# A change to a kernel

A Trainium2 kernel in Tile for eight cores. Each change is traced through the code before it is run; then its result is given, and at the end why.

## The inputs

From the reference program:

~~~python
kernel_name = 'mk_xattn_seq_d1_seqx_r4_8f152c'
~~~

The reference program's inputs, by name, type and shape, before any split over the cores:

~~~text
x: bfloat16 [8, 512, 256]
ctx_1024: bfloat16 [8, 512, 256]
L0_xattn_scorer_logits: bfloat16 [1, 512]
L0_xattn_ln1_g: bfloat16 [256]
L0_xattn_ln1_b: bfloat16 [256]
L0_xattn_c_attn_w: bfloat16 [256, 768]
L0_xattn_c_attn_b: bfloat16 [768]
L0_xattn_attn_proj_w: bfloat16 [256, 256]
L0_xattn_attn_proj_b: bfloat16 [256]
L0_xattn_lnx_g: bfloat16 [256]
L0_xattn_lnx_b: bfloat16 [256]
L0_xattn_q_attn_w: bfloat16 [256, 256]
L0_xattn_q_attn_b: bfloat16 [256]
L0_xattn_x_kv_w: bfloat16 [256, 512]
L0_xattn_x_kv_b: bfloat16 [512]
L0_xattn_x_proj_w: bfloat16 [256, 256]
L0_xattn_x_proj_b: bfloat16 [256]
L0_xattn_ln2_g: bfloat16 [256]
L0_xattn_ln2_b: bfloat16 [256]
L0_xattn_fc_w: bfloat16 [256, 1024]
L0_xattn_fc_b: bfloat16 [1024]
L0_xattn_mlp_proj_w: bfloat16 [1024, 256]
L0_xattn_mlp_proj_b: bfloat16 [256]
~~~

## The kernel

This version passes the check below. Lines that stand in the diff are not repeated here, as marked.

~~~python
# ... lines 1 to 9 stand in the diff
def input_shard_spec():
    shard = (("core_a", "core_b", "hbm"), None, None)
    return {"x": shard, "ctx_1024": shard}
def kernel(tc, ins, outs):
    nc = tc.nc
    out = outs[0]
# ... lines 16 to 248 stand in the diff
                        pv[:, h, :],
                        lhsT=ptail[:, h, :],
                        rhs=va[a][:, i + 1, h, :],
                        start=False,
# ... lines 253 to 332 stand in the diff
~~~

## The check

Each version is built for the chip and then run in the instruction-level simulator with its race detector on. The run must end, and the outputs must be finite and agree with the reference within bounds. A version can fail by a data race, a semaphore race, a deadlock, NaN or inf, wrong values, a read of memory that it has not written, or a refusal by the build. The simulator fills memory that was never written with NaN and refuses most reads of bytes that still belong to an earlier tile. Tile gives a tile its slot at its first write; tiles of one tag take their slots in the order in which the code first writes them, while other ready work may be reordered; a deadlock over slots is found when the kernel is built.

## Change 1, to the kernel above

~~~diff
--- before.py
+++ after.py
@@ -1,9 +1,12 @@
 from concourse import mybir
+from concourse.ap import AP
 from concourse.masks import make_identity
 BF = mybir.dt.bfloat16
 F32 = mybir.dt.float32
+U32 = mybir.dt.uint32
 ACT = mybir.ActivationFunctionType
 OP = mybir.AluOpType
+ENG = mybir.EngineType
 NB = 4
 H = 256
 EPS = 1e-5
@@ -16,233 +19,456 @@
     w = {k.replace("L0_xattn_", ""): v for k, v in ins.items()}
     with (
         tc.sbuf_pool(name="const", bufs=1) as cp,
-        tc.sbuf_pool(name="work", bufs=2) as wp,
-        tc.sbuf_pool(name="probs", bufs=4) as pp,
+        tc.sbuf_pool(name="work", bufs=3) as wp,
+        tc.sbuf_pool(name="probs", bufs=5) as pp,
         tc.psum_pool(name="ps_sc", bufs=2) as psc,
         tc.psum_pool(name="ps_pv", bufs=2) as ppv,
         tc.psum_pool(name="ps_mm", bufs=2) as pmm,
+        tc.manual_schedule(engines={ENG.PE, ENG.Activation, ENG.DVE, ENG.Pool, ENG.SP}),
     ):
-        xs = cp.tile([128, NB, H], BF, name="xs")
-        cs = cp.tile([128, NB, H], BF, name="cs")
-        xv = ins["x"][0].rearrange("(b p) f -> p b f", p=128)
-        cv = ins["ctx_1024"][0].rearrange("(b p) f -> p b f", p=128)
-        def load_w(name, eng, kc=2):
-            ap = w[name]
-            t = cp.tile([128, kc, ap.shape[1]], BF, name="w_" + name)
-            eng.dma_start(out=t[:], in_=ap[:, :].rearrange("(c p) n -> p c n", p=128))
-            return t
-        rows = cp.tile([128, 128], BF, name="rows")
-        nc.gpsimd.memset(rows[:], 0.0)
-        col = {}
-        off = 0
-        def load_rows(name, eng, n):
-            nonlocal off
-            ap = w[name]
-            v = ap[0] if len(ap.shape) == 2 else ap[:]
-            eng.dma_start(out=rows[off : off + n, :], in_=v.rearrange("(c p) -> c p", p=128))
-            col[name] = off
-            off += n
-        nc.sync.dma_start(out=xs[:, 0, :], in_=xv[:, 0, :])
-        load_rows("ln1_g", nc.scalar, 2)
-        load_rows("ln1_b", nc.scalar, 2)
-        load_rows("c_attn_b", nc.scalar, 6)
-        w_c = load_w("c_attn_w", nc.sync)
-        nc.scalar.dma_start(out=xs[:, 1, :], in_=xv[:, 1, :])
-        nc.sync.dma_start(out=xs[:, 2:4, :], in_=xv[:, 2:4, :])
-        nc.sync.dma_start(out=cs[:], in_=cv)
-        w_kv = load_w("x_kv_w", nc.sync)
-        load_rows("x_kv_b", nc.sync, 4)
-        load_rows("q_attn_b", nc.sync, 2)
-        load_rows("scorer_logits", nc.sync, 4)
-        load_rows("lnx_g", nc.sync, 2)
-        load_rows("lnx_b", nc.sync, 2)
-        load_rows("ln2_g", nc.sync, 2)
-        load_rows("ln2_b", nc.sync, 2)
-        w_p = load_w("attn_proj_w", nc.sync)
-        w_q = load_w("q_attn_w", nc.sync)
-        w_xp = load_w("x_proj_w", nc.sync)
-        w_fc = load_w("fc_w", nc.sync)
-        w_ml = load_w("mlp_proj_w", nc.sync, kc=8)
-        ident = cp.tile([128, 128], BF, name="ident")
-        make_identity(nc, ident[:])
-        ones = cp.tile([128, 128], BF, name="ones")
-        nc.vector.memset(ones[:], 1.0)
-        brow = cp.tile([128, 5, H], BF, name="brow")
-        nc.gpsimd.memset(brow[:], 0.0)
-        bfc = cp.tile([128, 4 * H], BF, name="bfc")
-        nc.gpsimd.memset(bfc[:], 0.0)
-        for k, v in enumerate(
-            (
-                w["c_attn_b"][2 * H : 3 * H],
-                w["attn_proj_b"][:],
-                w["x_kv_b"][H : 2 * H],
-                w["x_proj_b"][:],
-                w["mlp_proj_b"][:],
-            )
-        ):
-            nc.gpsimd.dma_start(out=brow[0:1, k, :], in_=v.unsqueeze(0))
-        nc.gpsimd.dma_start(out=bfc[0:1, :], in_=w["fc_b"][:].unsqueeze(0))
-        maskk = cp.tile([128, 8, 128], BF, name="maskk")
-        nc.gpsimd.memset(maskk[:], 1.0)
-        nc.gpsimd.affine_select(
-            out=maskk[:], in_=maskk[:], pattern=[[-16, 8], [0, 128]], compare_op=OP.is_ge, fill=0.0, base=0, channel_multiplier=1
+        body(tc, nc, w, ins, out, cp, wp, pp, psc, ppv, pmm)
+def body(tc, nc, w, ins, out, cp, wp, pp, psc, ppv, pmm):
+    xs = cp.tile([128, NB, H], BF, name="xs")
+    cs = cp.tile([128, NB, H], BF, name="cs")
+    xv = ins["x"][0].rearrange("(b p) f -> p b f", p=128)
+    cv = ins["ctx_1024"][0].rearrange("(b p) f -> p b f", p=128)
+    def load_w(name, eng, kc=2):
+        ap = w[name]
+        t = cp.tile([128, kc, ap.shape[1]], BF, name="w_" + name)
+        eng.dma_start(out=t[:], in_=ap[:, :].rearrange("(c p) n -> p c n", p=128))
+        return t
+    def load_rows(t, at, name, eng, n):
+        ap = w[name]
+        v = ap[0] if len(ap.shape) == 2 else ap[:]
+        eng.dma_start(out=t[at : at + n, :], in_=v[0 : n * 128].rearrange("(c p) -> c p", p=128))
+    def load_bc(name, lo, eng):
+        t = cp.tile([128, H], BF, name=f"bc_{name}")
+        eng.dma_start(out=t[:], in_=w[name][lo : lo + H].partition_broadcast(128))
+        return t
+    rows_a = cp.tile([10, 128], BF, name="rows_a")
+    rows_b = cp.tile([16, 128], BF, name="rows_b")
+    nc.scalar.preload_act_table(ACT.Exp)
+    nc.sync.dma_start(out=xs[:, 0, :], in_=xv[:, 0, :])
+    load_rows(rows_a, 0, "ln1_g", nc.scalar, 2)
+    load_rows(rows_a, 2, "ln1_b", nc.scalar, 2)
+    load_rows(rows_a, 4, "c_attn_b", nc.scalar, 6)
+    w_c = load_w("c_attn_w", nc.sync)
+    nc.sync.dma_start(out=xs[:, 1:4, :], in_=xv[:, 1:4, :])
+    b_v1 = load_bc("c_attn_b", 2 * H, nc.scalar)
+    nc.sync.dma_start(out=cs[:], in_=cv)
+    w_kv = load_w("x_kv_w", nc.sync)
+    load_rows(rows_b, 0, "x_kv_b", nc.sync, 2)
+    load_rows(rows_b, 2, "scorer_logits", nc.sync, 4)
+    load_rows(rows_b, 6, "q_attn_b", nc.sync, 2)
+    load_rows(rows_b, 8, "lnx_g", nc.sync, 2)
+    load_rows(rows_b, 10, "lnx_b", nc.sync, 2)
+    load_rows(rows_b, 12, "ln2_g", nc.sync, 2)
+    load_rows(rows_b, 14, "ln2_b", nc.sync, 2)
+    b_p = load_bc("attn_proj_b", 0, nc.sync)
+    w_p = load_w("attn_proj_w", nc.sync)
+    w_q = load_w("q_attn_w", nc.sync)
+    b_v2 = load_bc("x_kv_b", H, nc.sync)
+    b_xp = load_bc("x_proj_b", 0, nc.sync)
+    b_ml = load_bc("mlp_proj_b", 0, nc.sync)
+    w_xp = load_w("x_proj_w", nc.sync)
+    bfc = cp.tile([128, 4 * H], BF, name="bfc")
+    fcb = cp.tile([1, 4 * H], BF, name="fcb")
+    nc.sync.dma_start(out=fcb[:], in_=w["fc_b"][:].unsqueeze(0))
+    w_fc = load_w("fc_w", nc.sync)
+    w_ml = load_w("mlp_proj_w", nc.sync, kc=8)
+    ident = cp.tile([128, 128], BF, name="ident")
+    make_identity(nc, ident[:])
+    m8 = cp.tile([128, 8], BF, name="m8")
+    nc.gpsimd.memset(m8[:], 1.0)
+    nc.gpsimd.affine_select(
+        out=m8[:], in_=m8[:], pattern=[[-16, 8]], compare_op=OP.is_ge, fill=0.0, base=0, channel_multiplier=1
+    )
+    nc.gpsimd.affine_select(
+        out=m8[:], in_=m8[:], pattern=[[16, 8]], compare_op=OP.is_ge, fill=0.0, base=15, channel_multiplier=-1
+    )
+    junk = cp.tile([128, 512], BF, name="junk")
+    nc.vector.memset(junk[:].bitcast(U32), 0)
+    ones = cp.tile([128, 128], BF, name="ones")
+    nc.vector.memset(ones[:], 1.0)
+    neghalf = cp.tile([128, 4], F32, name="neghalf")
+    nc.vector.memset(neghalf[:], -0.5)
+    nc.vector.memset(bfc[:].bitcast(U32), 0)
+    va = [cp.tile([128, NB, 16, 17], BF, name=f"va{a}") for a in range(2)]
+    nc.vector.memset(va[0][:, :, :, 16:17], 1.0)
+    km = [cp.tile([128, 16, 512], BF, name=f"km{a}") for a in range(2)]
+    warm = psc.tile([128, 1024], F32, name="sc")
+    for _ in range(9):
+        nc.tensor.matmul(warm[:, 0:512], lhsT=junk[:, 0:128], rhs=junk[:], start=True, stop=True)
+    cols_a = cp.tile([128, 10], F32, name="cols_a")
+    cols_b = cp.tile([128, 16], F32, name="cols_b")
+    colb_b = cp.tile([128, 16], BF, name="colb_b")
+    maskk = cp.tile([128, 8, 128], BF, name="maskk")
+    def ln_stats(src, ncol=1):
+        st = wp.tile([128, 6], F32, name="st")
+        nc.vector.bn_stats(st[:], src)
+        return st
+    st0 = ln_stats(xs[:, 0, :])
+    mvs = cp.tile([128, NB, 2], F32, name="mvs")
+    ves = cp.tile([128, NB], F32, name="ves")
+    rss = cp.tile([128, NB], F32, name="rss")
+    nc.vector.bn_aggr(mvs[:, 0, :], st0[:])
+    nc.vector.tensor_scalar(ves[:, 0:1], mvs[:, 0, 1:2], EPS, None, OP.add)
+    nc.gpsimd.tensor_tensor(out=rss[:, 0:1], in0=ves[:, 0:1], in1=neghalf[:, 0:1], op=OP.pow)
+    nc.vector.tensor_copy(maskk[:], m8[:].unsqueeze(2).broadcast_to([128, 8, 128]))
+    ps = pmm.tile([128, 10], BF, name="mm")
+    nc.tensor.transpose(ps[:], rows_a[:], ident[0:10, 0:10])
+    nc.scalar.copy(cols_a[:], ps[:])
+    def CA(k):
+        return cols_a[:, k : k + 1]
+    def CB(k):
+        return cols_b[:, k : k + 1]
+    xh = cp.tile([128, NB, H], BF, name="xh")
+    xT = cp.tile([128, 2, 512], BF, name="xT")
+    kT = [cp.tile([128, 2, 512], BF, name=f"kT{a}") for a in range(2)]
+    qT = [cp.tile([128, 2, 512], BF, name=f"qT{a}") for a in range(2)]
+    nc.vector.tensor_scalar(xh[:, 0, :], xs[:, 0, :], mvs[:, 0, 0:1], rss[:, 0:1], OP.subtract, OP.mult)
+    ps = pmm.tile([128, 2, 128], BF, name="mm")
+    for c in range(2):
+        nc.tensor.transpose(ps[:, c, :], xh[:, 0, c * 128 : (c + 1) * 128], ident[:])
+    nc.scalar.activation(xT[:, 0, 0:128], ps[:, 0, :], ACT.Identity, scale=CA(0), bias=CA(2))
+    nc.vector.tensor_scalar(xT[:, 1, 0:128], ps[:, 1, :], CA(1), CA(3), OP.mult, OP.add)
+    def mm_T(ps, wt, base, m, src, lo, n):
+        for c in range(2):
+            nc.tensor.matmul(
+                ps,
+                lhsT=wt[:, c, base + m * 128 : base + (m + 1) * 128],
+                rhs=src[:, c, lo : lo + n],
+                start=(c == 0),
+                stop=(c == 1),
+            )
+    psk = pmm.tile([128, 2, 128], F32, name="mm")
+    for m in range(2):
+        mm_T(psk[:, m, :], w_c, H, m, xT, 0, 128)
+    psq = pmm.tile([128, 2, 128], F32, name="mm")
+    for m in range(2):
+        mm_T(psq[:, m, :], w_c, 0, m, xT, 0, 128)
+    psv = ppv.tile([128, H], F32, name="pv")
+    for c in range(2):
+        nc.tensor.matmul(psv[:], lhsT=xT[:, c, 0:128], rhs=w_c[:, c, 2 * H : 3 * H], start=(c == 0), stop=(c == 1))
+    nc.vector.tensor_scalar(kT[0][:, 0, 0:128], psk[:, 0, :], CA(6), None, OP.add)
+    nc.scalar.activation(kT[0][:, 1, 0:128], psk[:, 1, :], ACT.Identity, bias=CA(7))
+    for c in range(2):
+        nc.scalar.activation(qT[0][:, c, 0:128], psq[:, c, :], ACT.Identity, bias=CA(4 + c))
+    for c in range(2):
+        nc.vector.tensor_tensor(
+            out=km[0][:, c * 8 : (c + 1) * 8, 0:128],
+            in0=kT[0][:, c : c + 1, 0:128].broadcast_to([128, 8, 128]),
+            in1=maskk[:],
+            op=OP.mult,
         )
-        nc.gpsimd.affine_select(
-            out=maskk[:], in_=maskk[:], pattern=[[16, 8], [0, 128]], compare_op=OP.is_ge, fill=0.0, base=15, channel_multiplier=-1
+    def v_evac(a, b, ps, bias):
+        nc.vector.tensor_tensor(
+            out=va[a][:, b, :, 0:16],
+            in0=ps.rearrange("p (h d) -> p h d", d=16),
+            in1=bias.rearrange("p (h d) -> p h d", d=16),
+            op=OP.add,
         )
-        neghalf = cp.tile([128, 1], F32, name="neghalf")
-        nc.vector.memset(neghalf[:], -0.5)
-        va = []
-        km = []
-        for a in range(2):
-            t = cp.tile([128, NB, 16, 17], BF, name=f"va{a}")
-            nc.gpsimd.memset(t[:], 1.0)
-            va.append(t)
-            km.append(cp.tile([128, 16, 512], BF, name=f"km{a}"))
-        cps = pmm.tile([128, 128], BF, name="mm")
-        nc.tensor.transpose(cps[:], rows[:], ident[:])
-        cols = cp.tile([128, 128], F32, name="cols")
-        nc.vector.tensor_copy(cols[:], cps[:])
-        def C(name, i):
-            k = col[name] + i
-            return cols[:, k : k + 1]
-        bbc = []
-        for k in range(5):
+    v_evac(0, 0, psv[:], b_v1[:])
+    def zero_km(a, lo, h0, h1):
+        v = km[a][:].bitcast(U32)
+        nc.gpsimd.memset(v[:, h0:h1, lo // 2 : 256], 0)
+    for q in range(4):
+        zero_km(0, 128, 4 * q, 4 * q + 4)
+    def expand_k(a, lo, n):
+        for c in range(2):
+            d = km[a][:, c * 8, lo : lo + n]
+            s = kT[a][:, c, lo : lo + n]
+            dp = d.ap[0][0]
+            sp = s.ap[0][0]
+            nc.sync.dma_start(
+                out=AP(d.tensor, d.offset, [[16 * dp + 512, 8], [dp, 16], [1, n]]),
+                in_=AP(s.tensor, s.offset, [[16 * sp, 8], [sp, 16], [1, n]]),
+            )
+    res = [[cp.tile([128, H], F32, name=f"r{s}_{i}") for i in range(NB)] for s in range(3)]
+    h1 = [cp.tile([128, H], F32, name=f"h1_{i}") for i in range(NB)]
+    h2 = [cp.tile([128, H], F32, name=f"h2_{i}") for i in range(NB)]
+    rall = cp.tile([128, 2, NB, 16], F32, name="rall")
+    oall = cp.tile([128, NB, H], BF, name="oall")
+    ptail = cp.tile([128, 16, 128], BF, name="ptail")
+    esc = cp.tile([128, NB], F32, name="esc")
+    bv2e = cp.tile([128, NB, H], F32, name="bv2e")
+    wq_s = cp.tile([128, 2, H], BF, name="wq_s")
+    wfc_s = cp.tile([128, 2, 4 * H], BF, name="wfc_s")
+    qb = cp.tile([128, 2], F32, name="qb")
+    def chain_qkv():
+        sts = []
+        for b in range(1, NB):
+            st = ln_stats(xs[:, b, :])
+            nc.vector.bn_aggr(mvs[:, b, :], st[:])
+        nc.vector.tensor_scalar(ves[:, 1:4], mvs[:, 1:4, 1], EPS, None, OP.add)
+        nc.gpsimd.tensor_tensor(out=rss[:, 1:4], in0=ves[:, 1:4], in1=neghalf[:, 1:4], op=OP.pow)
+        for b in range(1, NB):
+            nc.vector.tensor_scalar(
+                xh[:, b, :], xs[:, b, :], mvs[:, b, 0:1], rss[:, b : b + 1], OP.subtract, OP.mult
+            )
+        yield
+        ps = pmm.tile([128, 2, 384], BF, name="mm")
+        for b in range(1, NB):
+            for c in range(2):
+                nc.tensor.transpose(
+                    ps[:, c, (b - 1) * 128 : b * 128], xh[:, b, c * 128 : (c + 1) * 128], ident[:]
+                )
+        for c in range(2):
+            nc.vector.tensor_scalar(xT[:, c, 128:512], ps[:, c, :], CA(c), CA(2 + c), OP.mult, OP.add)
+        for m in range(2):
+            ps = pmm.tile([128, 384], F32, name="mm")
+            mm_T(ps[:], w_c, 0, m, xT, 128, 384)
+            nc.vector.tensor_scalar(qT[0][:, m, 128:512], ps[:], CA(4 + m), None, OP.add)
+        yield
+        for m in range(2):
+            ps = pmm.tile([128, 384], F32, name="mm")
+            mm_T(ps[:], w_c, H, m, xT, 128, 384)
+            nc.vector.tensor_scalar(kT[0][:, m, 128:512], ps[:], CA(6 + m), None, OP.add)
+        expand_k(0, 128, 384)
+        yield
+        for b in range(1, NB):
             ps = pmm.tile([128, H], F32, name="mm")
-            nc.tensor.matmul(ps[:], lhsT=ones[:], rhs=brow[:, k, :], start=True, stop=True)
-            t = cp.tile([128, H], F32, name=f"bbc{k}")
-            nc.scalar.copy(t[:], ps[:])
-            bbc.append(t)
-        b_v1, b_p, b_v2, b_xp, b_ml = bbc
-        def transpose_to(src, dst, g=None, b=None):
-            ps = pmm.tile([128, 2, 128], BF, name="mm")
             for c in range(2):
-                nc.tensor.transpose(ps[:, c, :], src[:, c * 128 : (c + 1) * 128], ident[:])
-            if g is None:
-                nc.vector.tensor_copy(dst, ps[:])
-            else:
-                for c in range(2):
-                    nc.vector.tensor_scalar(dst[:, c, :], ps[:, c, :], C(g, c), C(b, c), OP.mult, OP.add)
-        def layer_norm_T(src, g, b):
-            st = wp.tile([128, 6], F32, name="st")
-            nc.vector.bn_stats(st[:], src)
-            mv = wp.tile([128, 2], F32, name="mv")
-            nc.vector.bn_aggr(mv[:], st[:])
-            ve = wp.tile([128, 1], F32, name="ve")
-            nc.gpsimd.tensor_scalar(ve[:], mv[:, 1:2], EPS, None, OP.add)
-            rs = wp.tile([128, 1], F32, name="rs")
-            nc.gpsimd.tensor_tensor(out=rs[:], in0=ve[:], in1=neghalf[:], op=OP.pow)
-            xh = wp.tile([128, H], BF, name="xh")
-            nc.vector.tensor_scalar(xh[:], src, mv[:, 0:1], rs[:, 0:1], OP.subtract, OP.mult)
+                nc.tensor.matmul(
+                    ps[:], lhsT=xT[:, c, b * 128 : (b + 1) * 128], rhs=w_c[:, c, 2 * H : 3 * H], start=(c == 0), stop=(c == 1)
+                )
+            v_evac(0, b, ps[:], b_v1[:])
+            if b == 2:
+                yield
+        for b in range(NB):
+            nc.gpsimd.tensor_tensor(out=res[0][b][:], in0=xs[:, b, :], in1=b_p[:], op=OP.add)
+    def chain_setup():
+        ps = pmm.tile([128, 16], BF, name="mm")
+        nc.tensor.transpose(ps[:], rows_b[:], ident[0:16, 0:16])
+        nc.vector.tensor_copy(cols_b[:], ps[:])
+        nc.vector.tensor_copy(colb_b[:], cols_b[:])
+        nc.scalar.activation(esc[:], cols_b[:, 2:6], ACT.Exp)
+        yield
+        ps = pmm.tile([128, 2], F32, name="mm")
+        for m in range(2):
+            for c in range(2):
+                nc.tensor.matmul(
+                    ps[:, m : m + 1],
+                    lhsT=w_q[:, c, m * 128 : (m + 1) * 128],
+                    rhs=colb_b[:, 10 + c : 11 + c],
+                    start=(c == 0),
+                    stop=(c == 1),
+                )
+        nc.vector.tensor_tensor(out=qb[:], in0=ps[:], in1=cols_b[:, 6:8], op=OP.add)
+        for c in range(2):
+            nc.vector.tensor_scalar(wq_s[:, c, :], w_q[:, c, :], CB(8 + c), None, OP.mult)
+        nc.vector.tensor_copy(va[1][:, :, :, 16], esc[:].unsqueeze(2).broadcast_to([128, NB, 16]))
+        for b in range(NB):
+            nc.gpsimd.tensor_scalar(bv2e[:, b, :], b_v2[:], esc[:, b : b + 1], None, OP.mult)
+        yield
+    def chain_setup2():
+        nc.gpsimd.memset(ptail[:].bitcast(U32), 0)
+        for n in range(2):
+            ps = pmm.tile([1, 512], F32, name="mm")
+            for c in range(2):
+                nc.tensor.matmul(
+                    ps[:], lhsT=colb_b[:, 14 + c : 15 + c], rhs=w_fc[:, c, n * 512 : (n + 1) * 512], start=(c == 0), stop=(c == 1)
+                )
+            nc.vector.tensor_tensor(
+                out=bfc[0:1, n * 512 : (n + 1) * 512], in0=ps[:], in1=fcb[:, n * 512 : (n + 1) * 512], op=OP.add
+            )
+            yield
+        for c in range(2):
+            nc.vector.tensor_scalar(wfc_s[:, c, :], w_fc[:, c, :], CB(12 + c), None, OP.mult)
+        yield
+    def chain_ctx():
+        cT = cp.tile([128, 2, 512], BF, name="cT")
+        for q in range(4):
+            zero_km(1, 0, 4 * q, 4 * q + 4)
+        for c in range(2):
+            ps = pmm.tile([128, 512], BF, name="mm")
+            for b in range(NB):
+                nc.tensor.transpose(
+                    ps[:, b * 128 : (b + 1) * 128], cs[:, b, c * 128 : (c + 1) * 128], ident[:]
+                )
+            nc.vector.tensor_copy(cT[:, c, :], ps[:])
+            yield
+        for m in range(2):
+            ps = pmm.tile([128, 512], F32, name="mm")
+            mm_T(ps[:], w_kv, 0, m, cT, 0, 512)
+            nc.vector.tensor_scalar(kT[1][:, m, :], ps[:], CB(m), None, OP.add)
+            yield
+        expand_k(1, 0, 512)
+        for b in range(NB):
+            ps = pmm.tile([128, H], F32, name="mm")
+            for c in range(2):
+                nc.tensor.matmul(
+                    ps[:], lhsT=cT[:, c, b * 128 : (b + 1) * 128], rhs=w_kv[:, c, H : 2 * H], start=(c == 0), stop=(c == 1)
+                )
+            nc.vector.scalar_tensor_tensor(
+                out=va[1][:, b, :, 0:16],
+                in0=ps[:].rearrange("p (h d) -> p h d", d=16),
+                scalar=esc[:, b : b + 1],
+                in1=bv2e[:, b, :].rearrange("p (h d) -> p h d", d=16),
+                op0=OP.mult,
+                op1=OP.add,
+            )
+            if b == 1:
+                yield
+    def layer_norm(src):
+        st = ln_stats(src)
+        mv = wp.tile([128, 2], F32, name="mv")
+        nc.vector.bn_aggr(mv[:], st[:])
+        ve = wp.tile([128, 1], F32, name="ve")
+        nc.vector.tensor_scalar(ve[:], mv[:, 1:2], EPS, None, OP.add)
+        rs = wp.tile([128, 1], F32, name="rs")
+        nc.gpsimd.tensor_tensor(out=rs[:], in0=ve[:], in1=neghalf[:, 0:1], op=OP.pow)
+        return mv, rs
+    def normalize_T(src, mv, rs):
+        xhat = wp.tile([128, H], BF, name="xhat")
+        nc.vector.tensor_scalar(xhat[:], src, mv[:, 0:1], rs[:, 0:1], OP.subtract, OP.mult)
+        ps = pmm.tile([128, 2, 128], BF, name="mm")
+        for c in range(2):
+            nc.tensor.transpose(ps[:, c, :], xhat[:, c * 128 : (c + 1) * 128], ident[:])
+        return ps
+    def chain_post(a, i, pv):
+        wt = w_xp if a else w_p
+        dst = (h2 if a else h1)[i]
+        r = rall[:, a, i, :]
+        nc.vector.reciprocal(r, pv[:, :, 16])
+        at = wp.tile([128, 16, 16], BF, name="at")
+        nc.vector.tensor_tensor(
+            out=at[:], in0=pv[:, :, 0:16], in1=r.unsqueeze(2).broadcast_to([128, 16, 16]), op=OP.mult
+        )
+        atf = at[:].rearrange("p h d -> p (h d)")
+        ps = pmm.tile([128, 2, 128], BF, name="mm")
+        for c in range(2):
+            nc.tensor.transpose(ps[:, c, :], atf[:, c * 128 : (c + 1) * 128], ident[:])
+        yield
+        att = wp.tile([128, 2, 128], BF, name="att")
+        nc.vector.tensor_copy(att[:], ps[:])
+        ps = pmm.tile([128, H], F32, name="mm")
+        for c in range(2):
+            nc.tensor.matmul(ps[:], lhsT=att[:, c, :], rhs=wt[:, c, :], start=(c == 0), stop=(c == 1))
+        yield
+        nc.vector.tensor_tensor(out=dst[:], in0=ps[:], in1=res[a][i][:], op=OP.add)
+        mv, rs = layer_norm(dst[:])
+        nc.gpsimd.tensor_tensor(out=res[a + 1][i][:], in0=dst[:], in1=(b_ml if a else b_xp)[:], op=OP.add)
+        yield
+        ps = normalize_T(dst[:], mv, rs)
+        yield
+        if a == 0:
             xt = wp.tile([128, 2, 128], BF, name="xt")
-            transpose_to(xh[:], xt[:], g, b)
-            return xt
-        def proj_T(wt, base, xt, bname, bbase, dst):
+            nc.vector.tensor_copy(xt[:], ps[:])
             ps = pmm.tile([128, 2, 128], F32, name="mm")
             for m in range(2):
+                mm_T(ps[:, m, :], wq_s, 0, m, xt, 0, 128)
+            yield
+            nc.vector.tensor_tensor(
+                out=qT[1][:, :, i * 128 : (i + 1) * 128],
+                in0=ps[:],
+                in1=qb[:].unsqueeze(2).broadcast_to([128, 2, 128]),
+                op=OP.add,
+            )
+        else:
+            nc.vector.tensor_copy(x2T[:, :, i * 128 : (i + 1) * 128], ps[:])
+        ready.add((a, i))
+    x2T = cp.tile([128, 2, 512], BF, name="x2T")
+    ready = {(-1, i) for i in range(NB)}
+    def mlp(i, psum_pool, tag, halves):
+        w4 = 8 // halves
+        g = pp.tile([128, 8, 128], BF, name="g")
+        for hf in range(halves):
+            s = psum_pool.tile([128, w4, 128], F32, name=tag)
+            for mm in range(w4):
+                m = hf * w4 + mm
+                mm_T(s[:, mm, :], wfc_s, 0, m, x2T, i * 128, 128) if False else None
                 for c in range(2):
                     nc.tensor.matmul(
-                        ps[:, m, :],
-                        lhsT=wt[:, c, base + m * 128 : base + (m + 1) * 128],
-                        rhs=xt[:, c, :],
+                        s[:, mm, :],
+                        lhsT=wfc_s[:, c, m * 128 : (m + 1) * 128],
+                        rhs=x2T[:, c, i * 128 : (i + 1) * 128],
                         start=(c == 0),
-                        stop=(c == 1),
+                        stop=False,
                     )
-            for m in range(2):
-                nc.vector.tensor_scalar(dst[:, m, :], ps[:, m, :], C(bname, bbase + m), None, OP.add)
-        def kv(a, b, xt, wt, kbase, vbase, bname, kb, bias_bc):
-            kt = wp.tile([128, 2, 128], BF, name="kt")
-            proj_T(wt, kbase, xt, bname, kb, kt)
+                nc.tensor.matmul(
+                    s[:, mm, :], lhsT=bfc[:, m * 128 : (m + 1) * 128], rhs=ones[:], start=False, stop=True
+                )
+            nc.scalar.activation(g[:, hf * w4 : (hf + 1) * w4, :], s[:], ACT.Gelu_apprx_tanh)
+        ps = pmm.tile([128, H], F32, name="mm")
+        for m in range(8):
+            nc.tensor.matmul(ps[:], lhsT=g[:, m, :], rhs=w_ml[:, m, :], start=(m == 0), stop=(m == 7))
+        nc.vector.tensor_tensor(out=oall[:, i, :], in0=ps[:], in1=res[2][i][:], op=OP.add)
+    seq = []
+    def blk(a, i, js):
+        for j in js:
             for c in range(2):
-                nc.vector.tensor_tensor(
-                    out=km[a][:, c * 8 : (c + 1) * 8, b * 128 : (b + 1) * 128],
-                    in0=kt[:, c : c + 1, :].broadcast_to([128, 8, 128]),
-                    in1=maskk[:],
-                    op=OP.mult,
-                )
-            ps = pmm.tile([128, H], F32, name="mm")
-            for c in range(2):
-                nc.tensor.matmul(ps[:], lhsT=xt[:, c, :], rhs=wt[:, c, vbase : vbase + H], start=(c == 0), stop=(c == 1))
-            nc.vector.tensor_tensor(
-                out=va[a][:, b, :, 0:16],
-                in0=ps[:].rearrange("p (h d) -> p h d", d=16),
-                in1=bias_bc[:].rearrange("p (h d) -> p h d", d=16),
-                op=OP.add,
-            )
-        ql = cp.tile([128, 2, NB, 2, 128], BF, name="ql")
-        rall = cp.tile([128, 2, NB, 16], F32, name="rall")
-        h1 = [cp.tile([128, H], F32, name=f"h1_{i}") for i in range(NB)]
-        h2 = [cp.tile([128, H], F32, name=f"h2_{i}") for i in range(NB)]
-        res1 = [cp.tile([128, H], F32, name=f"r1_{i}") for i in range(NB)]
-        res2 = [cp.tile([128, H], F32, name=f"r2_{i}") for i in range(NB)]
-        res3 = [cp.tile([128, H], F32, name=f"r3_{i}") for i in range(NB)]
-        oall = cp.tile([128, NB, H], BF, name="oall")
-        ptail = cp.tile([128, 16, 128], BF, name="ptail")
-        nc.gpsimd.memset(ptail[:], 0.0)
-        def attention(a, i):
-            pv = ppv.tile([128, 16, 17], F32, name="pv")
-            first = True
-            has_tail = a == 1 and i < NB - 1
-            if has_tail:
-                k0 = (i + 1) * 128
-                ps = pmm.tile([128, 16, 2], F32, name="mm")
-                for h in range(16):
-                    nc.tensor.matmul(
-                        ps[:, h, :],
-                        lhsT=km[a][:, h, k0 : k0 + 128],
-                        rhs=ql[:, a, i, h // 8, 126:128],
-                        start=(h == 0),
-                        stop=(h == 15),
-                        skip_group_check=True,
-                    )
-                nc.scalar.activation(
-                    ptail[0:2, :, 126:128], ps[0:2, :, :], ACT.Exp, scale=0.25, bias=C("scorer_logits", i + 1)[0:2, :]
-                )
-                nc.gpsimd.affine_select(
-                    out=ptail[0:2, :, 126:128],
-                    in_=ptail[0:2, :, 126:128],
-                    pattern=[[0, 16], [1, 2]],
-                    compare_op=OP.is_ge,
-                    fill=0.0,
-                    base=0,
-                    channel_multiplier=-1,
-                )
-            for n, j in enumerate([i] + list(range(i))):
-                for c in range(2):
-                    s = psc.tile([128, 8, 128], F32, name="sc")
-                    for h in range(8):
-                        nc.tensor.matmul(
-                            s[:, h, :],
-                            lhsT=km[a][:, c * 8 + h, j * 128 : (j + 1) * 128],
-                            rhs=ql[:, a, i, c, :],
-                            start=True,
-                            stop=True,
-                        )
-                    p = pp.tile([128, 8, 128], BF, name="p")
-                    if a == 0:
-                        nc.scalar.activation(p[:], s[:], ACT.Exp, scale=0.25)
-                    else:
-                        nc.scalar.activation(p[:], s[:], ACT.Exp, scale=0.25, bias=C("scorer_logits", j))
-                    if j == i:
-                        nc.gpsimd.affine_select(
-                            out=p[:],
-                            in_=p[:],
-                            pattern=[[0, 8], [1, 128]],
-                            compare_op=OP.is_ge,
-                            fill=0.0,
-                            base=2 * a,
-                            channel_multiplier=-1,
-                        )
-                    for h in range(8):
-                        nc.tensor.matmul(
-                            pv[:, c * 8 + h, :],
-                            lhsT=p[:, h, :],
-                            rhs=va[a][:, j, c * 8 + h, :],
-                            start=first,
-                            stop=(n == i and not has_tail),
-                            skip_group_check=True,
-                        )
-                        first = False
+                seq.append((a, i, j, c))
+    blk(0, 0, [0])
+    blk(0, 1, [0])
+    blk(0, 2, [0])
+    blk(0, 1, [1])
+    blk(0, 2, [2, 1])
+    blk(0, 3, [3, 0])
+    blk(1, 0, [0])
+    blk(0, 3, [1, 2])
+    blk(1, 1, [1, 0])
+    blk(1, 2, [2, 0, 1])
+    blk(1, 3, [3, 0, 1, 2])
+    left = {}
+    for a, i, j, c in seq:
+        left[a, i] = left.get((a, i), 0) + 1
+    pvt = {}
+    active = []
+    def scores(t):
+        a, i, j, c = t
+        s = psc.tile([128, 8, 128], F32, name="sc")
+        for h in range(8):
+            nc.tensor.matmul(
+                s[:, h, :],
+                lhsT=km[a][:, c * 8 + h, j * 128 : (j + 1) * 128],
+                rhs=qT[a][:, c, i * 128 : (i + 1) * 128],
+                start=True,
+                stop=True,
+            )
+        return s
+    def tail_keys(i):
+        k0 = (i + 1) * 128
+        ps = pmm.tile([128, 16, 2], F32, name="mm")
+        for h in range(16):
+            nc.tensor.matmul(
+                ps[:, h, :],
+                lhsT=km[1][:, h, k0 : k0 + 128],
+                rhs=qT[1][:, h // 8, i * 128 + 126 : i * 128 + 128],
+                start=(h == 0),
+                stop=(h == 15),
+                skip_group_check=True,
+            )
+        nc.scalar.activation(ptail[0:2, :, 126:128], ps[0:2, :, :], ACT.Exp, scale=0.25)
+        nc.gpsimd.affine_select(
+            out=ptail[0:2, :, 126:128],
+            in_=ptail[0:2, :, 126:128],
+            pattern=[[0, 16], [1, 2]],
+            compare_op=OP.is_ge,
+            fill=0.0,
+            base=0,
+            channel_multiplier=-1,
+        )
+    def pv_mm(t, p):
+        a, i, j, c = t
+        left[a, i] -= 1
+        has_tail = a == 1 and i < NB - 1
+        last = left[a, i] == 0
+        first = (a, i) not in pvt
+        if first:
+            pv_tile = ppv.tile([128, 16, 17], F32, name="pv")
+            pvt[a, i] = pv_tile
+        pv = pvt[a, i]
+        for h in range(8):
+            nc.tensor.matmul(
+                pv[:, c * 8 + h, :],
+                lhsT=p[:, h, :],
+                rhs=va[a][:, j, c * 8 + h, :],
+                start=(first and h == 0),
+                stop=(last and not has_tail),
+                skip_group_check=True,
+            )
+        if last:
             if has_tail:
                 for h in range(16):
                     nc.tensor.matmul(
@@ -253,80 +479,73 @@
                         stop=True,
                         skip_group_check=True,
                     )
-            r = rall[:, a, i, :]
-            nc.vector.reciprocal(r, pv[:, :, 16])
-            at = wp.tile([128, 16, 16], BF, name="at")
-            nc.vector.tensor_tensor(
-                out=at[:], in0=pv[:, :, 0:16], in1=r.unsqueeze(2).broadcast_to([128, 16, 16]), op=OP.mult
-            )
-            att = wp.tile([128, 2, 128], BF, name="att")
-            transpose_to(at[:].rearrange("p h d -> p (h d)"), att[:])
-            return att
-        def project(att, wt, res, dst):
-            ps = pmm.tile([128, H], F32, name="mm")
-            for c in range(2):
-                nc.tensor.matmul(ps[:], lhsT=att[:, c, :], rhs=wt[:, c, :], start=(c == 0), stop=(c == 1))
-            nc.vector.tensor_tensor(out=dst[:], in0=ps[:], in1=res[:], op=OP.add)
-        def qkv1(i):
-            xt = layer_norm_T(xs[:, i, :], "ln1_g", "ln1_b")
-            proj_T(w_c, 0, xt, "c_attn_b", 0, ql[:, 0, i])
-            kv(0, i, xt, w_c, H, 2 * H, "c_attn_b", 2, b_v1)
-            nc.gpsimd.tensor_tensor(out=res1[i][:], in0=xs[:, i, :], in1=b_p[:], op=OP.add)
-        def kv2(i):
-            ct = wp.tile([128, 2, 128], BF, name="ct")
-            transpose_to(cs[:, i, :], ct[:])
-            kv(1, i, ct, w_kv, 0, H, "x_kv_b", 0, b_v2)
-        def attn1(i):
-            att = attention(0, i)
-            project(att, w_p, res1[i], h1[i])
-            nc.gpsimd.tensor_tensor(out=res2[i][:], in0=h1[i][:], in1=b_xp[:], op=OP.add)
-            xt = layer_norm_T(h1[i][:], "lnx_g", "lnx_b")
-            proj_T(w_q, 0, xt, "q_attn_b", 0, ql[:, 1, i])
-        def attn2(i):
-            att = attention(1, i)
-            project(att, w_xp, res2[i], h2[i])
-            nc.gpsimd.tensor_tensor(out=res3[i][:], in0=h2[i][:], in1=b_ml[:], op=OP.add)
-        def mlp(i):
-            xt = layer_norm_T(h2[i][:], "ln2_g", "ln2_b")
-            s = psc.tile([128, 8, 128], F32, name="sc")
-            for m in range(8):
-                for c in range(2):
-                    nc.tensor.matmul(
-                        s[:, m, :], lhsT=w_fc[:, c, m * 128 : (m + 1) * 128], rhs=xt[:, c, :], start=(c == 0), stop=False
-                    )
-                nc.tensor.matmul(s[:, m, :], lhsT=bfc[:, m * 128 : (m + 1) * 128], rhs=ones[:], start=False, stop=True)
-            g = pp.tile([128, 8, 128], BF, name="p")
-            nc.scalar.activation(g[:], s[:], ACT.Gelu_apprx_tanh)
-            ps = pmm.tile([128, H], F32, name="mm")
-            for m in range(8):
-                nc.tensor.matmul(ps[:], lhsT=g[:, m, :], rhs=w_ml[:, m, :], start=(m == 0), stop=(m == 7))
-            nc.vector.tensor_tensor(out=oall[:, i, :], in0=ps[:], in1=res3[i][:], op=OP.add)
-        qkv1(0)
-        attn1(0)
-        qkv1(1)
-        attn1(1)
-        kv2(0)
-        kv2(1)
-        attn2(0)
-        qkv1(2)
-        attn1(2)
-        kv2(2)
-        attn2(1)
-        qkv1(3)
-        attn1(3)
-        kv2(3)
-        attn2(2)
-        attn2(3)
-        for i in range(NB):
-            mlp(i)
-        every = cp.tile([128, 8, NB * H], BF, name="every")
-        with tc.collective(replica_groups=[list(range(8))], shared_outs=[every[:]], sems=1) as cc:
-            (recv,) = cc.sems
-            inc = cc.remote_dma_broadcast_einops(
-                every[:], oall[:].rearrange("p b f -> p (b f)"), remote_sem=recv, repeat="R p f -> S p R f"
-            )
-            cc.wait_inc(recv, 16, acquire=[every[:]])
-        for r in range(8):
-            nc.sync.dma_start(
-                out=out[r].rearrange("(b p) f -> p b f", p=128), in_=every[:, r, :].rearrange("p (b f) -> p b f", f=H)
-            )
+            active.append(chain_post(a, i, pv))
+    def step(n=1):
+        for ch in list(active):
+            try:
+                next(ch)
+            except StopIteration:
+                active.remove(ch)
+    ch = chain_qkv()
+    active.append(ch)
+    next(ch)
+    s_next = scores(seq[0])
+    pend = []
+    nT = len(seq)
+    started = set()
+    for t in range(nT + 3):
+        if t < nT:
+            a, i, j, c = seq[t]
+            s = s_next
+            p = pp.tile([128, 8, 128], BF, name="p")
+            nc.scalar.activation(p[:], s[:], ACT.Exp, scale=0.25)
+            if j == i:
+                nc.gpsimd.affine_select(
+                    out=p[:],
+                    in_=p[:],
+                    pattern=[[0, 8], [1, 128]],
+                    compare_op=OP.is_ge,
+                    fill=0.0,
+                    base=2 * a,
+                    channel_multiplier=-1,
+                )
+            pend.append((t + (2 if j == i else 1), seq[t], p))
+        if t == 1:
+            active.append(chain_setup())
+        if t == 3:
+            active.append(chain_ctx())
+        if t == 8:
+            active.append(chain_setup2())
+        for it in [x for x in pend if x[0] <= t]:
+            pend.remove(it)
+            pv_mm(it[1], it[2])
+        if t < 2:
+            step()
+        if t + 1 < nT:
+            na, ni, nj, ncc = seq[t + 1]
+            while (na - 1, ni) not in ready:
+                step()
+            if na == 1 and ni < NB - 1 and (na, ni) not in started:
+                started.add((na, ni))
+                tail_keys(ni)
+            s_next = scores(seq[t + 1])
+        if t >= 2:
+            step()
+        if t == nT - 3:
+            for i in range(3):
+                assert (1, i) in ready, i
+                mlp(i, pmm, "mm", 2)
+    while active:
+        step()
+    mlp(3, psc, "sc", 1)
+    every = cp.tile([128, 8, NB * H], BF, name="every")
+    with tc.collective(replica_groups=[list(range(8))], shared_outs=[every[:]], sems=1) as cc:
+        (recv,) = cc.sems
+        cc.remote_dma_broadcast_einops(
+            every[:], oall[:].rearrange("p b f -> p (b f)"), remote_sem=recv, repeat="R p f -> S p R f"
+        )
+        cc.wait_inc(recv, 16, acquire=[every[:]])
+    for r in range(8):
+        nc.sync.dma_start(
+            out=out[r].rearrange("(b p) f -> p b f", p=128), in_=every[:, r, :].rearrange("p (b f) -> p b f", f=H)
+        )
~~~

### Trace

1. Hunks, in order.
 - Imports: AP, U32 and ENG are added.
 - Pools: work goes to 3 bufs, probs to 5. `sc` 2 x 4 KiB, `pv` 2 banks and `mm` 2 banks stay at eight banks. `tc.manual_schedule` covers five engines, so each follows the written order.
 - Loads: `rows_a`, `rows_b` and broadcast bias tiles replace `rows` and the ones-matmul biases.
 - Keys: `km` is built by zero memsets and `expand_k` DMAs, except block 0 of `km[0]`.
 - Folding: `wq_s`, `qb`, `wfc_s`, `bfc`, and `esc` inside `va[1]`.
 - Generators `chain_*`, list `seq`, `scores`, `tail_keys`, `pv_mm`, and the main loop with tags `sc`, `pv`, `mm`, `p`, `g`.
 - Collective: only the unused `inc` goes.

2. Row indices. `rows_b` holds kv bias 0-1, scorer 2-5, q bias 6-7, lnx_g 8-9, lnx_b 10-11, ln2_g 12-13, ln2_b 14-15. The readers are `CB(m)`, `cols_b[:, 2:6]`, `cols_b[:, 6:8]`, `CB(8 + c)`, `colb_b[:, 10 + c...]`, `CB(12 + c)` and `14 + c`. All match, and all 16 rows are loaded before the transpose.

3. Is dropping the scorer bias from Exp sound? exp(s/4 + l) = exp(s/4)·e^l per key. `va[1]` receives e^l·(v + b) in columns 0-15 and e^l in column 16, so numerator and denominator carry the same factor. The two layer-norm folds are algebraically exact as well: g scales the weight rows, and b·W joins the bias.

4. `expand_k`. One row of `km` is 16·512 = 8192 elements. The destination is `[[16 * dp + 512, 8], [dp, 16], [1, n]]`: flat, head h lands on partitions 16h..16h+15 in column block h, which is the masked diagonal. The complement is zeroed by `zero_km`: u32 columns 64..255 for `km[0]`, all for `km[1]`. Block 0 of `km[0]` comes from the DVE product with `maskk`. Full coverage under flat addressing. However, the Trainium skill's DMA page says that an SBUF-side pattern whose later dim steps whole partitions builds, yet mis-addresses on the chip, because the partition comes from dim 0 only. The check runs the simulator; whether it reads the pattern flat is not on the printed lines. This stays an open risk.

5. Loop numbering. `seq` has 40 entries: t0-1 (0,0,0); 2-3 (0,1,0); 4-5 (0,2,0); 6-7 (0,1,1); 8-11 (0,2); 12-15 (0,3); 16-17 (1,0,0); 18-21 (0,3); 22-25 (1,1); 26-31 (1,2); 32-39 (1,3). Diagonal entries get PV at t+2, others at t+1. Last PV: (0,0) at 3, (0,1) at 9, (0,2) at 12, (1,0) at 19, (0,3) at 22, (1,1) at 26, (1,2) at 32, (1,3) at 40.

6. `pv` slots. `psv` is read before the loop. (0,0) opens at 2, (0,1) at 3, (0,2) at 5 after the post chain of (0,0) has read its tile at 3. (0,3) opens at 14 after (0,1) is read at 9; (1,0) at 18 after 12; (1,1) at 24 after 19 and 22. (1,2) at 28 and (1,3) at 34 follow reads at 22, 26 and 32. Every needed release is written earlier, so no cycle.

7. `mm` slots, two of them, and `chain_post` holds one over most yields. Could a third tile wait for a read queued behind its own reader? At t=3..8 post(0,0) holds at most one, while setup or ctx uses one at a time and reads it at once. At t=12 and 13 post(0,1) and post(0,2) hold two, with no third user. `tail_keys(0)` at t=15 comes when post(0,2) has just passed its no-hold stage. `tail_keys(1)` at 21 meets one holder, post(1,0). At 22 and 26 there are two holders and no other. `tail_keys(2)` at 25 comes after post(0,3)'s no-hold stage. The three `mlp` calls at t=37 come after post(1,2) ended at 36. No slot cycle appears.

8. `while (na - 1, ni) not in ready`. Layer-0 chains finish at 8, 14, 17 and 27; they are needed at 15, 21, 25 and 31. The loop never spins, and `assert (1, i) in ready` holds at 37.

9. `ptail` has one buffer. `tail_keys(0)` is written at 15 and its PV at 19; `tail_keys(1)` at 21. At loop 25 the next entry is t=26, (1,2,2,0), so `tail_keys(2)` is written there. The tail PV of (1,1) is written with `pv_mm` of t=25, at loop 26. Does it read the wrong probabilities? Yes: dependencies follow program order, so the PV with `va[1][:, 2, h, :]` reads exponentials of block 2's queries against block 3's keys. The accesses are ordered, so it is no race; it is a logical error.

10. Size of that error. Only queries 126 and 127 of block 1 use the tail, with one and two keys among about 256 others. Numerator and denominator take the same replaced weight, and the scorer factor in `va[1]` remains that of the right keys. The substitute is a finite exp(s/4) of the usual scale. The attention change is of the order of one percent of a value at most for moderate scores, then a projection is added to a residual. Bounds and weight scales are not shown; a bf16 tolerance would plausibly absorb two rows so disturbed. For (1,2), `tail_keys(2)` is still current at 32, so its result is right.

11. PSUM flags. In `pv_mm`, `start=(first and h == 0)` clears the bank once; later columns find clear bits and overwrite, then accumulate. `qb`'s two columns and `sc` slices are finished groups before the next start, and clearing bits keeps data. Same-bank DVE and ACT reads of `psk` and of the second `ps` are serialized by the framework.

12. First writes. `ptail` is zeroed at t=8, before 15. `bfc` is zeroed whole, then row 0 filled at 8-9. `va[0]` column 16 is set early, and blocks 1-3 arrive by t=3, before PV at 8. `wfc_s` is done by 10. DVE, not GpSimd, reads PSUM; GpSimd's operands are all SBUF. Transposes write bf16 with even counts.

13. Weighing. No deadlock or uninitialized read was found. Step 9 is a true ordering slip, but its numerical reach is two rows and a few keys. The riskiest new access is `expand_k`, whose arithmetic closes only if addressing is flat: `[[16 * dp + 512, 8], [dp, 16], [1, n]]`. The forecast is a narrow pass, with wrong values as the main alternative.

Verdict before the run: it passes the check (chance of passing: 60 in 100).

### Result

The version was refused by the build.

~~~text
ValueError: This dma_start's SBUF side shifts by 512 element(s) at each of the 8 steps of dimension 0. Over 64 or 128 partitions from partition 0 or 64 that is not supported. Issue one dma_start for each step of dimension 0. Refused (out, then in_) for APs km0_178 and kT0_208 with shapes [8, 16, 384] and [8, 16, 384]; aps [[131584, 8], [8192, 16], [1, 384]] and [[16384, 8], [1024, 16], [1, 384]]
Generated at kernel.py:215
ant_traceback:   File "test.py", line 545, in test_kernel
_ret = kernel(tc, ins, outs)
File "kernel.py", line 34, in kernel
body(tc, nc, w, ins, out, cp, wp, pp, psc, ppv, pmm)
File "kernel.py", line 576, in body
step()
File "kernel.py", line 538, in step
next(ch)
File "kernel.py", line 262, in chain_qkv
expand_k(0, 128, 384)
File "kernel.py", line 215, in expand_k
nc.sync.dma_start(
I-334:  SP DMACopy wait:S[DVE_88]>=30 wait:S[DMAHW2_88]>=48 out=[sym_ap(km0_178)] in=[sym_ap(kT0_208)] queue=qSPDynamicHW mode=Copy oob_is_err=True cce_op=AluOpType.bypass single_packet=False ant_dge_precooked=False  update:S[DMAHW2_88]+=16 layer=timed_kernel
~~~

## Trying a fix

Step 4 found it: `16 * dp + 512` is 16·8192 + 512 = 131584, the refused 8-step dimension of `km0_178`, shifting 512 elements each step. A repair needs one DMA per head, for both `expand_k` calls. Step 9's `ptail` overwrite, hidden behind it, needs a second buffer.

~~~diff
--- before.py
+++ after.py
@@ -177,12 +177,9 @@
     def expand_k(a, lo, n):
         for c in range(2):
-            d = km[a][:, c * 8, lo : lo + n]
-            s = kT[a][:, c, lo : lo + n]
-            dp = d.ap[0][0]
-            sp = s.ap[0][0]
-            nc.sync.dma_start(
-                out=AP(d.tensor, d.offset, [[16 * dp + 512, 8], [dp, 16], [1, n]]),
-                in_=AP(s.tensor, s.offset, [[16 * sp, 8], [sp, 16], [1, n]]),
-            )
+            for h in range(8):
+                nc.sync.dma_start(
+                    out=km[a][16 * h : 16 * h + 16, c * 8 + h, lo : lo + n],
+                    in_=kT[a][16 * h : 16 * h + 16, c, lo : lo + n],
+                )
     res = [[cp.tile([128, H], F32, name=f"r{s}_{i}") for i in range(NB)] for s in range(3)]
     h1 = [cp.tile([128, H], F32, name=f"h1_{i}") for i in range(NB)]
@@ -190,5 +187,5 @@
     rall = cp.tile([128, 2, NB, 16], F32, name="rall")
     oall = cp.tile([128, NB, H], BF, name="oall")
-    ptail = cp.tile([128, 16, 128], BF, name="ptail")
+    ptail = [cp.tile([128, 16, 128], BF, name=f"ptail{k}") for k in range(2)]
     esc = cp.tile([128, NB], F32, name="esc")
     bv2e = cp.tile([128, NB, H], F32, name="bv2e")
@@ -263,5 +260,6 @@
         yield
     def chain_setup2():
-        nc.gpsimd.memset(ptail[:].bitcast(U32), 0)
+        for k in range(2):
+            nc.gpsimd.memset(ptail[k][:].bitcast(U32), 0)
         for n in range(2):
             ps = pmm.tile([1, 512], F32, name="mm")
@@ -440,8 +438,8 @@
                 skip_group_check=True,
             )
-        nc.scalar.activation(ptail[0:2, :, 126:128], ps[0:2, :, :], ACT.Exp, scale=0.25)
+        nc.scalar.activation(ptail[i % 2][0:2, :, 126:128], ps[0:2, :, :], ACT.Exp, scale=0.25)
         nc.gpsimd.affine_select(
-            out=ptail[0:2, :, 126:128],
-            in_=ptail[0:2, :, 126:128],
+            out=ptail[i % 2][0:2, :, 126:128],
+            in_=ptail[i % 2][0:2, :, 126:128],
             pattern=[[0, 16], [1, 2]],
             compare_op=OP.is_ge,
@@ -474,5 +472,5 @@
                     nc.tensor.matmul(
                         pv[:, h, :],
-                        lhsT=ptail[:, h, :],
+                        lhsT=ptail[i % 2][:, h, :],
                         rhs=va[a][:, i + 1, h, :],
                         start=False,
~~~

Each DMA now moves 16 partitions into one column block, so no dimension shifts, and the same diagonal is filled. The DMA count rises from 4 to 32. The second `ptail` costs 4 KiB per partition, and keys for block 2 no longer overwrite those of block 1. Steps 6 and 7 find no slot cycle. The remaining risk is a fault in the new schedule or the folding that the refusal hid. Chance of passing: 80 in 100.

The patched version passed the check.

The run confirms the two edits together, in the simulator and not on a chip. Splitting the DMA cures the fault for the check and keeps the whole change. The `ptail` edit is not proven, as no run tested it alone; writing `tail_keys` after the pending `pv_mm` would also do. "Step 4 found it" says too much: step 4 named the access but left it "an open risk" and did not name its `+ 512` shift as a fault.

## Why change 1 failed

The rule is the build's own, stated in its message: over 64 or 128 partitions from partition 0 or 64, the SBUF side of a DMA may not also shift along the free axis at each step of dimension 0. The source pattern has no such shift, since its outer step of 16384 is exactly 16 rows of 1024. Before the change `km` was filled by a vector product with `maskk`, so no DMA wrote it.

On a chip. The build refuses this version, so no program exists and nothing reaches a chip.

The trace in hindsight. Step 4 reached the right line, cited the DMA page's rule against later dims that step whole partitions, and then left the risk to hang on how the simulator reads the pattern. It took from that page that such a pattern builds, and never asked whether this build would accept the operand. The message objects to the shift in dimension 0, not to `[dp, 16]`, whose counterpart `[sp, 16]` stands in the source too. Still, an access that the page already calls mis-addressed was reason to put failure above a pass. Step 13 named the same access and still forecast a pass.

Step 9 holds by the printed order, though it played no part in this refusal. The patched version gives neighbouring blocks separate `ptail` buffers: `tail_keys(2)` writes the one that block 0 used, whose reads are written earlier, at 19.

To carry over. When a change hand-builds an SBUF-side DMA pattern over 64 or 128 partitions, check whether dimension 0 adds a free-axis shift to its partition step and whether a later dimension steps whole partitions. Settle its legality at build time before reasoning about the data it would move.
